# A change to a kernel

A Trainium2 kernel in raw Bass. Each change is traced through the code before it is run; then its result is given, and at the end why.

## The inputs

From the reference program:

~~~python
kernel_name = 'mk_decoder_preln_d1_seqx_r8_1c11e7'
~~~

The reference program's inputs, by name, type and shape:

~~~text
x: float32 [16, 256, 128]
ctx_1024: float32 [16, 1601, 128]
L0_attn_Wqkv: float32 [8, 24]
L0_attn_bqkv: float32 [24]
L0_attn_Wr: float32 [128, 128]
L0_attn_br: float32 [128]
L0_xattn_W: float32 [128, 128]
L0_xattn_b: float32 [128]
L0_ffn_gate_w: float32 [8, 128]
L0_ffn_gate_bias: float32 [8]
L0_ffn_w1: float32 [8, 256, 128]
L0_ffn_w2: float32 [8, 128, 256]
L0_ffn_w3: float32 [8, 256, 128]
L0_ffn_sw1: float32 [256, 128]
L0_ffn_sw2: float32 [128, 256]
L0_ffn_sw3: float32 [256, 128]
~~~

## The kernel

This version passes the check below. Parts that the changes do not touch are left out, as marked.

~~~python
from contextlib import ExitStack
import numpy as np
import concourse.bass as bass
from concourse import mybir
ALU = mybir.AluOpType
ACT = mybir.ActivationFunctionType
AX = mybir.AxisListType
F32 = mybir.dt.float32
F32R = mybir.dt.float32r
BF16 = mybir.dt.bfloat16
U32 = mybir.dt.uint32
P = 128
B, S, D = 16, 256, 128
T = S // P
NT = B * T
H = 16
HE = D // H
HA = 2
HG = H // HA
NG = 4
M = 1601
MB = M // P
MR = M - MB * P
MF = MB * P
NB = MB + 1
H0 = 7 * P
MF3 = H0 + 512
TAIL = M - MF3
HW = (H0, M - H0)
E = 8
INTER = 256
NE = E + 1
WS = NE * 2 * INTER // B
EPS = 1e-5
SCALE = float(1.0 / np.sqrt(np.float32(HE)))
NEG = -1.0e30
TERMS_Q = ((0, 3), (0, 2), (0, 1))
QROWS = 48
KROWS = 51
C_ID, C_MASK, C_U, C_ONE, C_CNT, C_BV, C_BR, C_BIAS, C_GB, C_IOTA, C_END = 0, 128, 256, 384, 512, 544, 672, 800, 804, 812, 820
def decoder_kernel(nc, x, ctx, ctxT, consts, wq, wk, wv, wr, wx, gate, w13, w2, out):
    with ExitStack() as stack:
        def sb(name, shape, dt=F32):
            return stack.enter_context(nc.sbuf_tensor(name, shape, dt))
        def sem(name):
            return stack.enter_context(nc.semaphore(name))
        ps = stack.enter_context(nc.psum_tensor("banks", [P, 8, 512], F32))
        dq = nc.dram_tensor("stack_parts", [2, HA, 3, P // HA, S], BF16).ap()
        dm = nc.dram_tensor("max_parts", [3, H, S], BF16).ap()
        cst = sb("cst", [P, C_END])
        ident_bf = sb("ident_bf", [P, P], BF16)
        mask_bf = sb("mask_bf", [P, NG, P], BF16)
        half = sb("half", [P, 2 * T])
        wq_sb, wk_sb, wv_sb = sb("wq_sb", [P, P]), sb("wk_sb", [P, P]), sb("wv_sb", [P, P])
        wr_sb, wx_sb = sb("wr_sb", [P, P]), sb("wx_sb", [P, P])
        gate_sb = sb("gate_sb", [P, E])
        w13_raw = sb("w13_raw", [P, NE, 2 * INTER])
        w13_hi = sb("w13_hi", [P, NE, 2 * INTER], F32R)
        w13_lo = sb("w13_lo", [P, NE, 2 * INTER], F32R)
        w2_sb = sb("w2_sb", [P, NE, INTER // P, D])
        ident = cst[:, C_ID:C_ID + P]
        upper = cst[:, C_U:C_U + P]
        ones = cst[:, C_ONE:C_ONE + P]
        xall = sb("xall", [P, NT, D])
        st = sb("st", [P, T, 6])
        mv = sb("mv", [P, T, 2])
        rstd = sb("rstd", [P, 2, T])
# ... lines 68 to 87 left out
        prob = [sb(f"prob{n}", [P, 3 * 512]) for n in range(2)]
# ... lines 89 to 100 left out
        xprob = [sb(f"xprob{n}", [P, 7 * P]) for n in range(2)]
# ... lines 102 to 104 left out
        s = {n: sem(n) for n in (
# ... lines 106 to 116 left out
            "half_done", "w2_in", "w13_hi_done", "w13_lo_done", "xt_sb", "xmin_done", "xdiff_done", "xc_done", "xw_step", "xden_done", "xw_done", "out_done")}
        def apart(eng, name, value):
            eng.wait_ge(s[name], value)
            eng.sem_inc(passed[eng.engine], 1)
        passed = {e.engine: sem(f"passed_{n}") for n, e in (("dve", nc.vector), ("pool", nc.gpsimd), ("sp", nc.sync))}
        def flat(b0, n):
            return ps[:].rearrange("p b n -> p (b n)")[:, b0 * 512:b0 * 512 + n]
        def heads4(c0):
            return [4 * c0 + c for c in range(4)]
        xn3, xn3T = sb("xn3", [P, D]), sb("xn3T", [P, P])
        x3_hi, x3_lo = sb("x3_hi", [P, P], F32R), sb("x3_lo", [P, P], F32R)
        lmax, esum, erec = sb("lmax", [P, 1]), sb("esum", [P, 1]), sb("erec", [P, 1])
        ex, sc, biased, top = sb("ex", [P, E]), sb("sc", [P, E]), sb("biased", [P, E]), sb("top", [P, 8])
        topi, topf, oh = sb("topi", [P, 8], U32), sb("topf", [P, 2]), sb("oh", [P, E])
        comb = sb("comb", [P, NE])
        hs = [sb(f"hs{n}", [P, INTER]) for n in range(2)]
        h = [sb(f"h{n}", [P, INTER]) for n in range(2)]
        hT = [sb(f"hT{n}", [P, INTER]) for n in range(2)]
        for n in ("ln3_stats", "ln3_aggr", "ln3_eps", "ln3_rstd", "xn3_done", "xn3T_ps", "xn3T_sb", "lg_ps", "lmax_done", "ex_done",
                  "rt", "comb_init", "comb_done", "xT_split", "up_ps", "silu_done", "h_done", "hT_ps", "hT_sb", "y_ps", "y_done"):
            s[n] = sem(n)
        def over_tiles(eng, tile):
            tile(0, False)
            with eng.Fori(1, NT) as k:
                tile(k, True)
        def moe_pe(pe):
            pe.wait_ge(s["w13_lo_done"], B)
            pe.wait_ge(s["w2_in"], 16)
            pe.wait_ge(s["x3_done"], 4 * B)
            pe.wait_ge(s["oT_sb"], 2 * B)
            def tile(k, later):
                pe.wait_ge(s["xn3_done"], k + 1)
                if later:
                    pe.wait_ge(s["y_done"], k)
                pe.transpose(ps[:, 0, 0:P], xn3[:], ident).then_inc(s["xn3T_ps"], 1)
                pe.wait_ge(s["xn3T_sb"], k + 1)
                pe.matmul(ps[:, 1, 0:E], lhsT=xn3T[:], rhs=gate_sb[:], start=True, stop=True).then_inc(s["lg_ps"], 1)
                pe.wait_ge(s["xT_split"], 2 * k + 2)
                def up(e):
                    if e >= 2:
                        pe.wait_ge(s["h_done"], NE * k + e - 1)
                        pe.wait_ge(s["silu_done"], NE * k + e - 1)
                    for n, (a, b) in enumerate(((x3_hi, w13_hi), (x3_hi, w13_lo), (x3_lo, w13_hi))):
                        mm = pe.matmul(ps[:, 2 + e % 2, :], lhsT=a[:], rhs=b[:, e, :], start=(n == 0), stop=(n == 2))
                    mm.then_inc(s["up_ps"], 1)
                up(0)
                for e in range(NE):
                    if e + 1 < NE:
                        up(e + 1)
                    pe.wait_ge(s["h_done"], NE * k + e + 1)
                    if e >= 2:
                        pe.wait_ge(s["hT_sb"], NE * k + e - 1)
                    for c in range(2):
                        mm = pe.transpose(ps[:, 4 + e % 2, c * P:(c + 1) * P], h[e % 2][:, c * P:(c + 1) * P], ident)
                    mm.then_inc(s["hT_ps"], 1)
                    pe.wait_ge(s["hT_sb"], NE * k + e + 1)
                    for c in range(2):
                        mm = pe.matmul(ps[:, 6, 0:D], lhsT=hT[e % 2][:, c * P:(c + 1) * P], rhs=w2_sb[:, e, c, :],
                                       start=(e == 0 and c == 0), stop=(e == NE - 1 and c == 1))
                mm.then_inc(s["y_ps"], 1)
            over_tiles(pe, tile)
        def moe_act(act):
            def tile(k, later):
                act.wait_ge(s["xn3T_ps"], k + 1)
                act.copy(xn3T[:], ps[:, 0, 0:P]).then_inc(s["xn3T_sb"], 1)
                act.wait_ge(s["lmax_done"], k + 1)
                act.activation(ex[:], ps[:, 1, 0:E], ACT.Exp, bias=lmax[:], accum_out=esum[:]).then_inc(s["ex_done"], 1)
                for e in range(NE):
                    act.wait_ge(s["up_ps"], NE * k + e + 1)
                    if e >= 2:
                        act.wait_ge(s["h_done"], NE * k + e - 1)
                    act.activation(hs[e % 2][:], ps[:, 2 + e % 2, 0:INTER], ACT.Silu).then_inc(s["silu_done"], 1)
                    act.wait_ge(s["hT_ps"], NE * k + e + 1)
                    act.copy(hT[e % 2][:], ps[:, 4 + e % 2, 0:INTER]).then_inc(s["hT_sb"], 1)
            over_tiles(act, tile)
        def moe_dve(dve):
            dve.memset(comb[:], 1.0).then_inc(s["comb_init"], 1)
            dve.wait_ge(s["comb_init"], 1)
            dve.wait_ge(s["x3_done"], 4 * B)
            def tile(k, later):
                if later:
                    apart(dve, "xn3_done", k)
                dve.bn_stats(st[:, 0, :], xall[:, bass.ds(k, 1), :]).then_inc(s["ln3_stats"], 1)
                apart(dve, "ln3_stats", k + 1)
                dve.bn_aggr(mv[:, 0, :], st[:, 0, :]).then_inc(s["ln3_aggr"], 1)
                dve.wait_ge(s["ln3_rstd"], k + 1)
                dve.tensor_scalar(xn3[:].unsqueeze(1), xall[:, bass.ds(k, 1), :], mv[:, 0, 0:1], rstd[:, 1, 0:1], ALU.subtract, ALU.mult
                                  ).then_inc(s["xn3_done"], 1)
                dve.wait_ge(s["lg_ps"], k + 1)
                dve.tensor_reduce(lmax[:], ps[:, 1, 0:E], AX.X, ALU.max, negate=True).then_inc(s["lmax_done"], 1)
                dve.wait_ge(s["ex_done"], k + 1)
                dve.reciprocal(erec[:], esum[:]).then_inc(s["rt"], 1)
                dve.wait_ge(s["rt"], 8 * k + 1)
                dve.tensor_scalar(sc[:], ex[:], erec[:], None, ALU.mult).then_inc(s["rt"], 1)
                dve.wait_ge(s["rt"], 8 * k + 2)
                dve.tensor_tensor(biased[:], sc[:], cst[:, C_GB:C_GB + E], ALU.add).then_inc(s["rt"], 1)
                apart(dve, "rt", 8 * k + 3)
                dve.max(top[:], biased[:]).then_inc(s["rt"], 1)
                apart(dve, "rt", 8 * k + 4)
                dve.max_index(topi[:], top[:], biased[:]).then_inc(s["rt"], 1)
                dve.wait_ge(s["rt"], 8 * k + 5)
                dve.tensor_copy(topf[:], topi[:, 0:2]).then_inc(s["rt"], 1)
                dve.wait_ge(s["rt"], 8 * k + 6)
                iota = cst[:, C_IOTA:C_IOTA + E]
                dve.tensor_scalar(oh[:], iota, topf[:, 0:1], None, ALU.is_equal).then_inc(s["rt"], 1)
                dve.wait_ge(s["rt"], 8 * k + 7)
                dve.scalar_tensor_tensor(oh[:], iota, topf[:, 1:2], oh[:], ALU.is_equal, ALU.add).then_inc(s["rt"], 1)
                dve.wait_ge(s["rt"], 8 * k + 8)
                if later:
                    dve.wait_ge(s["y_ps"], k)
                dve.tensor_tensor(comb[:, 0:E], oh[:], sc[:], ALU.mult).then_inc(s["comb_done"], 1)
                dve.wait_ge(s["comb_done"], k + 1)
                for e in range(NE):
                    dve.wait_ge(s["silu_done"], NE * k + e + 1)
                    if e >= 2:
                        dve.wait_ge(s["hT_ps"], NE * k + e - 1)
                    dve.scalar_tensor_tensor(h[e % 2][:], ps[:, 2 + e % 2, INTER:2 * INTER], comb[:, e:e + 1], hs[e % 2][:],
                                             ALU.mult, ALU.mult).then_inc(s["h_done"], 1)
                dve.wait_ge(s["y_ps"], k + 1)
                dve.tensor_tensor(xall[:, bass.ds(k, 1), :], ps[:, 6, 0:D].unsqueeze(1), xall[:, bass.ds(k, 1), :], ALU.add
                                  ).then_inc(s["y_done"], 1)
            over_tiles(dve, tile)
        def moe_pool(pool):
            pool.wait_ge(s["x3_done"], 4 * B)
            def tile(k, later):
                apart(pool, "ln3_aggr", k + 1)
                pool.tensor_scalar(rstd[:, 0, 0:1], mv[:, 0, 1:2], EPS, None, ALU.add).then_inc(s["ln3_eps"], 1)
                pool.wait_ge(s["ln3_eps"], k + 1)
                pool.tensor_tensor(rstd[:, 1, 0:1], rstd[:, 0, 0:1], half[:, 0:1], ALU.pow).then_inc(s["ln3_rstd"], 1)
                apart(pool, "xn3T_sb", k + 1)
                if later:
                    apart(pool, "y_ps", k)
                pool.tensor_copy(x3_hi[:], xn3T[:]).then_inc(s["xT_split"], 1)
                pool.wait_ge(s["xT_split"], 2 * k + 1)
                pool.tensor_tensor(x3_lo[:], xn3T[:], x3_hi[:].bitcast(F32), ALU.subtract).then_inc(s["xT_split"], 1)
            over_tiles(pool, tile)
        block = stack.enter_context(nc.Block())
        def batches(step):
            def run(eng):
                step(-1, False, False, True)
                step(0, True, False, True)
                with eng.Fori(1, B - 1) as i:
                    step(i, True, True, True)
                step(B - 1, True, True, False)
                step(B, False, True, False)
            return run
        UNITS = [(t, hf) for t in range(T) for hf in range(2)]
        @block.sync
        def _(sp):
            xt = x.rearrange("b (t p) d -> p (b t) d", p=P)
            sp.dma_start(xall[:, 0:2 * T, :], xt[:, 0:2 * T, :]).then_inc(s["x_first_in"], 16)
            sp.dma_start(cst[:], consts).then_inc(s["consts_in"], 16)
            for dst, src in ((wq_sb, wq), (wk_sb, wk), (wv_sb, wv), (wr_sb, wr), (wx_sb, wx), (gate_sb, gate)):
                sp.dma_start(dst[:], src).then_inc(s["weights_in"], 16)
            sp.dma_start(infoT[:], ctxT[0]).then_inc(s["infoT_in"], 16)
            sp.dma_start(xall[:, 2 * T:NT, :], xt[:, 2 * T:NT, :]).then_inc(s["x_in"], 16)
            sp.dma_start(w13_raw[:], w13.rearrange("e p n -> p e n")).then_inc(s["w13_in"], 16)
            sp.dma_start(w2_sb[:], w2).then_inc(s["w2_in"], 16)
            def step(i, new, old, nxt):
                if new and old:
                    apart(sp, "info_hi_done", 2 * i)
                    apart(sp, "info_lo_done", i)
                    sp.dma_start(infoT[:], ctxT[bass.ds(i, 1)].rearrange("o d m -> (o d) m")).then_inc(s["infoT_in"], 16)
                if new:
                    apart(sp, "msplit_step", 4 * i + 4)
                    sp.dma_start(dm.rearrange("c h t -> h c t"), mparts[:]).then_inc(s["mparts_out"], 16)
                    apart(sp, "mparts_out", 16 * i + 16)
                    for a in range(HA):
                        sp.dma_start(qst[64 * a + QROWS:64 * a + KROWS].rearrange("r g t -> r (g t)"),
                                     dm[:, a * HG:(a + 1) * HG, :].rearrange("c g t -> c (g t)")
                                     ).then_inc(s["mrows_in"], 16)
                if nxt:
                    apart(sp, "split_step", 4 * i + 8)
                    for z in range(2):
                        for a in range(HA):
                            sp.dma_start(dq[z, a].rearrange("c p t -> p c t"), parts[64 * a:64 * a + 64, :, z, :]
                                         ).then_inc(s["parts_out"], 16)
                    apart(sp, "parts_out", 64 * i + 128)
                if new:
                    if old:
                        apart(sp, "xpv_ps", 4 * i)
                    sp.dma_start(info[:, 0:MB, :], ctx[bass.ds(i, 1), 0:MF, :].rearrange("o (m p) d -> p (o m) d", p=P)
                                 ).then_inc(s["info_in"], 16)
                    sp.dma_start(info[0:MR, MB, :], ctx[bass.ds(i, 1), MF:M, :].rearrange("o p d -> (o p) d")
                                 ).then_inc(s["info_in"], 16)
                if nxt:
                    rows = dq.rearrange("z a c (e g) t -> z a (c e) (g t)", e=HE)
                    for a in range(HA):
                        if new:
                            apart(sp, "gamma_ps", 12 * i + 6 * a + 6)
                        r = 64 * a
                        for n in (3, 2, 1):
                            sp.dma_start(qst[r:r + n * HE].rearrange("r g t -> r (g t)"), rows[0, a, 0:n * HE]
                                         ).then_inc(s["stack_in"], 16)
                            for m in range(n):
                                sp.dma_start(kst[r + m * HE:r + (m + 1) * HE].rearrange("r g t -> r (g t)"),
                                             rows[1, a, (3 - n) * HE:(4 - n) * HE]).then_inc(s["stack_in"], 16)
                            r += n * HE
            batches(step)(sp)
            out_tiles = out.rearrange("b (t p) d -> p (b t) d", p=P)
            sp.wait_ge(s["y_done"], NT)
            sp.dma_start(out_tiles, xall[:]).then_inc(s["out_done"], 16)
            sp.wait_ge(s["out_done"], 16)
        @block.tensor
        def _(pe):
            pe.wait_ge(s["consts_in"], 16)
            pe.wait_ge(s["weights_in"], 16 * 6)
            pe.wait_ge(s["const_done"], 3)
            def step(i, new, old, nxt):
                j, f = i - 1, i + 1
                def alpha(u0, u1):
# ... lines 328 to 509 left out
        def _(act):
            act.wait_ge(s["consts_in"], 16)
            def step(i, new, old, nxt):
# ... lines 513 to 534 left out
                def cross_exp(u):
                    t, hf = UNITS[u]
                    act.wait_ge(s["xmax_done"], 4 * j + u + 1)
                    if u >= 2:
                        act.wait_ge(s["xt_ps"], 8 * j + 2 * u - 2)
                    act.activation(xprob[hf][:, 0:HW[hf]], flat(0, HW[hf]), ACT.Exp, bias=xmax[:, u:u + 1],
                                   accum_out=xsum[:, u:u + 1]).then_inc(s["xexp_done"], 1)
# ... lines 542 to 565 left out
                def p_exp(n):
                    for kind in range(3):
                        v = 3 * n + kind
                        act.wait_ge(s["gamma_ps"], 12 * i + v + 1)
                        if kind == 0 and n >= 2:
                            act.wait_ge(s["pv_ps"], NG * i + n - 1)
                        act.activation(prob[n % 2][:, kind * 512:(kind + 1) * 512], ps[:, 5 + v % 2, :], ACT.Exp, scale=SCALE
                                       ).then_inc(s["p_exp"], 1)
                if new:
                    p_exp(0)
                if old:
                    cross_copy(3)
                if new:
# ... lines 579 to 581 left out
                    if old:
                        act.wait_ge(s["xs_ps"], 4 * i)
                    act.copy(info_hi[:], infoT[:, 0:MF3]).then_inc(s["info_hi_done"], 1)
                    act.copy(info_tail[:], infoT[:, MF3:M]).then_inc(s["info_hi_done"], 1)
                    if not old:
                        act.wait_ge(s["w13_in"], 16)
                    w = w13_hi[:].rearrange("p e n -> p (e n)")
                    act.copy(w[:, bass.ds(i * WS, WS)], w13_raw[:].rearrange("p e n -> p (e n)")[:, bass.ds(i * WS, WS)]
# ... lines 590 to 593 left out
        def _(dve):
            dve.wait_ge(s["consts_in"], 16)
            dve.tensor_copy(ident_bf[:], ident).then_inc(s["const_done"], 1)
            dve.tensor_copy(mask_bf[:], cst[:, C_MASK:C_MASK + P].unsqueeze(1).to_broadcast([P, NG, P])).then_inc(s["const_done"], 1)
            dve.memset(vaug[:], 1.0)
            dve.memset(xprob[1][:], 0.0)
            dve.memset(kst[:], 1.0).then_inc(s["const_done"], 1)
            dve.wait_ge(s["const_done"], 3)
            def step(i, new, old, nxt):
                j, f = i - 1, i + 1
                def normalised(b, mvt, r, dst, rs, done):
                    dve.wait_ge(s[rs], b + 1)
                    for t in range(T):
                        dve.tensor_scalar(dst[:, t:t + 1, :], xall[:, bass.ds(2 * b + t, 1), :], mvt[:, t, 0:1], r[:, 1, t:t + 1],
                                          ALU.subtract, ALU.mult).then_inc(s[done], 1)
                def statistics(b, stt, mvt, stats, aggr):
                    for t in range(T):
                        dve.bn_stats(stt[:, t, :], xall[:, bass.ds(2 * b + t, 1), :]).then_inc(s[stats], 1)
                    apart(dve, stats, 2 * b + 2)
                    for t in range(T):
                        dve.bn_aggr(mvt[:, t, :], stt[:, t, :]).then_inc(s[aggr], 1)
# ... lines 615 to 628 left out
                def cross_max(u):
                    t, hf = UNITS[u]
                    dve.wait_ge(s["xs_ps"], 4 * j + u + 1)
                    dve.tensor_reduce(xmax[:, u:u + 1], flat(0, HW[hf]), AX.X, ALU.max, negate=True).then_inc(s["xmax_done"], 1)
                def three_parts(name, count, src, rest, dst):
                    dve.tensor_copy(dst[:, 0], src).then_inc(s[name], 1)
                    dve.wait_ge(s[name], 4 * count + 1)
                    dve.tensor_tensor(rest, src, dst[:, 0], ALU.subtract).then_inc(s[name], 1)
                    dve.wait_ge(s[name], 4 * count + 2)
                    dve.tensor_copy(dst[:, 1], rest).then_inc(s[name], 1)
                    dve.wait_ge(s[name], 4 * count + 3)
                    dve.tensor_tensor(dst[:, 2], rest, dst[:, 1], ALU.subtract).then_inc(s[name], 1)
# ... lines 641 to 729 left out
        def _(pool):
# ... lines 731 to 733 left out
            def inverse_deviation(b, mvt, r, aggr, eps, rs):
                apart(pool, aggr, 2 * b + 2)
                pool.tensor_scalar(r[:, 0, :], mvt[:, :, 1], EPS, None, ALU.add).then_inc(s[eps], 1)
                pool.wait_ge(s[eps], b + 1)
                pool.tensor_tensor(r[:, 1, :], r[:, 0, :], half[:, 0:T], ALU.pow).then_inc(s[rs], 1)
            def step(i, new, old, nxt):
                j, f = i - 1, i + 1
                if nxt:
                    inverse_deviation(f, mv, rstd, "ln1_aggr", "ln1_eps", "ln1_rstd")
                if old:
                    pool.wait_ge(s["rden_done"], j + 1)
                    pool.wait_ge(s["num_done"], j + 1)
                    pool.tensor_tensor(on[:].rearrange("p t (h e) -> p (t h) e", e=HE), num[:].rearrange("p t (h e) -> p (t h) e", e=HE),
                                       rden[:].rearrange("p t h -> p (t h)").unsqueeze(2).to_broadcast([P, T * H, HE]), ALU.mult
                                       ).then_inc(s["on_done"], 1)
                if old:
                    inverse_deviation(j, mv2, rstd2, "ln2_aggr", "ln2_eps", "ln2_rstd")
                if new:
                    pool.tensor_tensor(xb[:], xall[:, bass.ds(2 * i, T), :],
                                       cst[:, C_BR:C_BR + D].unsqueeze(1).to_broadcast([P, T, D]), ALU.add).then_inc(s["xb_done"], 1)
                if new:
                    pool.wait_ge(s["em_done"], i + 1)
                    pool.tensor_tensor(emc[:].rearrange("p t h -> p (t h)"), em[:].rearrange("p t h -> p (t h)"), cst[:, C_CNT:C_CNT + T * H],
                                       ALU.mult).then_inc(s["emc_done"], 1)
                    pool.wait_ge(s["sv_sb"], i + 1)
                    pool.tensor_tensor(emsv[:].rearrange("p t (h e) -> p (t h) e", e=HE), sv[:].rearrange("p t (h e) -> p (t h) e", e=HE),
                                       em[:].rearrange("p t h -> p (t h)").unsqueeze(2).to_broadcast([P, T * H, HE]), ALU.mult
                                       ).then_inc(s["emsv_done"], 1)
                if old:
                    pool.wait_ge(s["xmin_done"], j + 1)
                    n2 = xmax[:].rearrange("p (t f) -> p t f", f=2)
                    pool.tensor_tensor(xdiff[:].rearrange("p (t f) -> p t f", f=2), xmin[:].unsqueeze(2).to_broadcast([P, T, 2]), n2,
                                       ALU.subtract).then_inc(s["xdiff_done"], 1)
                    pool.wait_ge(s["xc_done"], j + 1)
                    pool.tensor_tensor(xcs[:], xc[:], xsum[:], ALU.mult).then_inc(s["xw_step"], 1)
                    pool.wait_ge(s["xw_step"], j + 1)
                    cs = xcs[:].rearrange("p (t f) -> p t f", f=2)
                    pool.tensor_tensor(xden[:], cs[:, :, 0], cs[:, :, 1], ALU.add).then_inc(s["xden_done"], 1)
                    pool.wait_ge(s["xrec_done"], j + 1)
                    pool.tensor_tensor(xw[:].rearrange("p (t f) -> p t f", f=2), xc[:].rearrange("p (t f) -> p t f", f=2),
                                       xrec[:].unsqueeze(2).to_broadcast([P, T, 2]), ALU.mult).then_inc(s["xw_done"], 1)
                if new:
                    for n in range(NG):
                        for kind in range(3):
                            apart(pool, "p_exp", 12 * i + 3 * n + kind + 1)
                            v = prob[n % 2][:, kind * 512:(kind + 1) * 512]
                            if kind < 2:
                                v = v.rearrange("p (c q) -> p c q", c=2)[:, :, 0:P]
                            else:
                                v = v.rearrange("p (c q) -> p c q", c=4)
                            pool.affine_select(out=v, in_=v, compare_op=ALU.is_gt, fill=0.0, base=0,
                                               pattern=[[0, 4 if kind == 2 else 2], [1, P]], channel_multiplier=-1
                                               ).then_inc(s["p_masked"], 1)
                    pool.wait_ge(s["info_hi_done"], 2 * i + 2)
                    pool.tensor_tensor(info_lo[:], infoT[:, 0:MF3], info_hi[:].bitcast(F32), ALU.subtract).then_inc(s["info_lo_done"], 1)
                    pool.wait_ge(s["w13_hi_done"], i + 1)
                    cols = bass.ds(i * WS, WS)
                    pool.tensor_tensor(w13_lo[:].rearrange("p e n -> p (e n)")[:, cols], w13_raw[:].rearrange("p e n -> p (e n)")[:, cols],
                                       w13_hi[:].rearrange("p e n -> p (e n)").bitcast(F32)[:, cols], ALU.subtract
                                       ).then_inc(s["w13_lo_done"], 1)
            batches(step)(pool)
            moe_pool(pool)
def constants(bv, br, bq, bk, bx, gate_bias):
# ... lines 797 to 808 left out
    c[:, C_IOTA:C_IOTA + E] = np.arange(E)
    return c
def kernel(**inputs):
    import concourse.bacc as bacc
    from concourse.bass_utils import run_bass_kernel_spmd
    a = {n: np.asarray(v) for n, v in inputs.items()}
    wqkv, bqkv = a["L0_attn_Wqkv"], a["L0_attn_bqkv"]
    heads = np.arange(H)
    wq, wk, wv = (np.zeros((P, P), np.float32) for _ in range(3))
    for h in heads:
        rows = slice(h * HE, (h + 1) * HE)
        col = (h // HG) * 64 + np.arange(HE) * HG + h % HG
        wq[rows, col] = wqkv[:, 0:HE]
        wk[rows, col] = wqkv[:, HE:2 * HE]
        wv[rows, rows] = wqkv[:, 2 * HE:]
    order = lambda b: np.tile(np.repeat(b, HG), HA)
    consts = constants(np.tile(bqkv[2 * HE:], H), a["L0_attn_br"], order(bqkv[0:HE]), order(bqkv[HE:2 * HE]), a["L0_xattn_b"],
                       a["L0_ffn_gate_bias"])
    w1 = np.concatenate([a["L0_ffn_w1"], a["L0_ffn_sw1"][None]])
    w3 = np.concatenate([a["L0_ffn_w3"], a["L0_ffn_sw3"][None]])
    w2 = np.concatenate([a["L0_ffn_w2"], a["L0_ffn_sw2"][None]])
    arrays = {
        "x": a["x"], "ctx": a["ctx_1024"], "ctxT": a["ctx_1024"].transpose(0, 2, 1), "consts": consts,
        "wq": wq, "wk": wk, "wv": wv, "wr": a["L0_attn_Wr"], "wx": a["L0_xattn_W"].T, "gate": a["L0_ffn_gate_w"].T,
        "w13": np.concatenate([w1, w3], axis=1).transpose(0, 2, 1),
        "w2": w2.reshape(NE, D, INTER // P, P).transpose(3, 0, 2, 1),
    }
    arrays = {f"in_{n}": np.ascontiguousarray(v) for n, v in arrays.items()}
    nc = bacc.Bacc("TRN2", target_bir_lowering=False, num_devices=1)
    args = [nc.dram_tensor(n, v.shape, mybir.dt.from_np(v.dtype), kind="ExternalInput").ap() for n, v in arrays.items()]
    out = nc.dram_tensor("out", (B, S, D), F32, kind="ExternalOutput").ap()
    decoder_kernel(nc, *args, out)
    r = run_bass_kernel_spmd(nc, [arrays], core_ids=[0])
    return r.results[0]["out"]
~~~

## The check

Each version is built for the chip and then run in the instruction-level simulator with its race detector on. The run must end, and the outputs must be finite and agree with the reference within bounds. A version can fail by a data race, a semaphore race, a deadlock, NaN or inf, wrong values, a read of memory that it has not written, or a refusal by the build. The simulator fills memory that was never written with NaN and refuses most reads of bytes that still belong to an earlier tile.

## Change 1, to the kernel above

~~~diff
--- before.py
+++ after.py
@@ -29,12 +29,14 @@
 HW = (H0, M - H0)
 E = 8
 INTER = 256
+GT = 4
+GN = GT * P
+NGR = NT // GT
 NE = E + 1
 WS = NE * 2 * INTER // B
 EPS = 1e-5
 SCALE = float(1.0 / np.sqrt(np.float32(HE)))
 NEG = -1.0e30
-TERMS_Q = ((0, 3), (0, 2), (0, 1))
 QROWS = 48
 KROWS = 51
 C_ID, C_MASK, C_U, C_ONE, C_CNT, C_BV, C_BR, C_BIAS, C_GB, C_IOTA, C_END = 0, 128, 256, 384, 512, 544, 672, 800, 804, 812, 820
@@ -54,7 +56,7 @@
         wq_sb, wk_sb, wv_sb = sb("wq_sb", [P, P]), sb("wk_sb", [P, P]), sb("wv_sb", [P, P])
         wr_sb, wx_sb = sb("wr_sb", [P, P]), sb("wx_sb", [P, P])
         gate_sb = sb("gate_sb", [P, E])
-        w13_raw = sb("w13_raw", [P, NE, 2 * INTER])
+        w13_raw = sb("w13_raw", [P, WS])
         w13_hi = sb("w13_hi", [P, NE, 2 * INTER], F32R)
         w13_lo = sb("w13_lo", [P, NE, 2 * INTER], F32R)
         w2_sb = sb("w2_sb", [P, NE, INTER // P, D])
@@ -121,135 +123,230 @@
         passed = {e.engine: sem(f"passed_{n}") for n, e in (("dve", nc.vector), ("pool", nc.gpsimd), ("sp", nc.sync))}
         def flat(b0, n):
             return ps[:].rearrange("p b n -> p (b n)")[:, b0 * 512:b0 * 512 + n]
-        def heads4(c0):
-            return [4 * c0 + c for c in range(4)]
-        xn3, xn3T = sb("xn3", [P, D]), sb("xn3T", [P, P])
-        x3_hi, x3_lo = sb("x3_hi", [P, P], F32R), sb("x3_lo", [P, P], F32R)
-        lmax, esum, erec = sb("lmax", [P, 1]), sb("esum", [P, 1]), sb("erec", [P, 1])
-        ex, sc, biased, top = sb("ex", [P, E]), sb("sc", [P, E]), sb("biased", [P, E]), sb("top", [P, 8])
-        topi, topf, oh = sb("topi", [P, 8], U32), sb("topf", [P, 2]), sb("oh", [P, E])
-        comb = sb("comb", [P, NE])
-        hs = [sb(f"hs{n}", [P, INTER]) for n in range(2)]
-        h = [sb(f"h{n}", [P, INTER]) for n in range(2)]
-        hT = [sb(f"hT{n}", [P, INTER]) for n in range(2)]
-        for n in ("ln3_stats", "ln3_aggr", "ln3_eps", "ln3_rstd", "xn3_done", "xn3T_ps", "xn3T_sb", "lg_ps", "lmax_done", "ex_done",
-                  "rt", "comb_init", "comb_done", "xT_split", "up_ps", "silu_done", "h_done", "hT_ps", "hT_sb", "y_ps", "y_done"):
+        xn3 = xprob[0][:, 0:GN].rearrange("p (t d) -> p t d", t=GT)
+        xn3T = xprob[1][:, 0:GN]
+        x3_hi, x3_lo = sb("x3_hi", [P, NT * P], F32R), sb("x3_lo", [P, NT * P], F32R)
+        st3, mv3, rstd3 = sb("st3", [P, GT, 6]), sb("mv3", [P, GT, 2]), sb("rstd3", [P, 2, GT])
+        logit, ex, sc, biased, eq, oh1, oh2, comb = (sb(n, [P, NT, E]) for n in
+                                                     ("logit", "ex", "sc", "biased", "eq", "oh1", "oh2", "comb"))
+        lmax, esum, erec, m1, i1, m2, i2 = (sb(n, [P, NT]) for n in ("lmax", "esum", "erec", "m1", "i1", "m2", "i2"))
+        comb_g = sb("comb_g", [P, GT, E])
+        sil = [prob[z][:, 2 * GN:3 * GN] for z in range(2)]
+        h = [[prob[n][:, z * GN:(z + 1) * GN] for z in range(2)] for n in range(2)]
+        for n in ("ln3_stats", "ln3_aggr", "ln3_eps", "ln3_rstd", "xn3_done", "xn3T_ps", "xn3T_sb", "x3_lo_done", "lg_ps", "lg_sb",
+                  "route", "ex_done", "comb_done", "comb_g_done",
+                  "up_ps", "silu_done", "h_done", "y_ps", "shared_done", "acc_done"):
             s[n] = sem(n)
-        def over_tiles(eng, tile):
-            tile(0, False)
-            with eng.Fori(1, NT) as k:
-                tile(k, True)
+        def shared_pass(step):
+            def run(eng):
+                step(-1, False, True, False)
+                step(0, True, True, False)
+                with eng.Fori(1, NGR - 1) as g:
+                    step(g, True, True, True)
+                step(NGR - 1, True, False, True)
+            return run
+        def routed_pass(eng, group):
+            group(0, False)
+            with eng.Fori(1, NGR) as g:
+                group(g, True)
         def moe_pe(pe):
             pe.wait_ge(s["w13_lo_done"], B)
             pe.wait_ge(s["w2_in"], 16)
             pe.wait_ge(s["x3_done"], 4 * B)
+            pe.wait_ge(s["xt_sb"], 8 * B)
             pe.wait_ge(s["oT_sb"], 2 * B)
-            def tile(k, later):
-                pe.wait_ge(s["xn3_done"], k + 1)
-                if later:
-                    pe.wait_ge(s["y_done"], k)
-                pe.transpose(ps[:, 0, 0:P], xn3[:], ident).then_inc(s["xn3T_ps"], 1)
-                pe.wait_ge(s["xn3T_sb"], k + 1)
-                pe.matmul(ps[:, 1, 0:E], lhsT=xn3T[:], rhs=gate_sb[:], start=True, stop=True).then_inc(s["lg_ps"], 1)
-                pe.wait_ge(s["xT_split"], 2 * k + 2)
-                def up(e):
-                    if e >= 2:
-                        pe.wait_ge(s["h_done"], NE * k + e - 1)
-                        pe.wait_ge(s["silu_done"], NE * k + e - 1)
-                    for n, (a, b) in enumerate(((x3_hi, w13_hi), (x3_hi, w13_lo), (x3_lo, w13_hi))):
-                        mm = pe.matmul(ps[:, 2 + e % 2, :], lhsT=a[:], rhs=b[:, e, :], start=(n == 0), stop=(n == 2))
+            pe.wait_ge(s["p_exp"], 12 * B)
+            def up(u, g, e, later):
+                for z in range(2):
+                    if later:
+                        pe.wait_ge(s["h_done"], 2 * u - 1 + z)
+                    for half_w in range(2):
+                        w = slice(half_w * INTER + z * P, half_w * INTER + (z + 1) * P)
+                        for n, (a, b) in enumerate(((w13_hi, x3_hi), (w13_lo, x3_hi), (w13_hi, x3_lo))):
+                            mm = pe.matmul(ps[:, 2 * z + half_w, :], lhsT=a[:, e, w], rhs=b[:, bass.ds(g * GN, GN)],
+                                           start=(n == 0), stop=(n == 2))
                     mm.then_inc(s["up_ps"], 1)
-                up(0)
-                for e in range(NE):
-                    if e + 1 < NE:
-                        up(e + 1)
-                    pe.wait_ge(s["h_done"], NE * k + e + 1)
-                    if e >= 2:
-                        pe.wait_ge(s["hT_sb"], NE * k + e - 1)
-                    for c in range(2):
-                        mm = pe.transpose(ps[:, 4 + e % 2, c * P:(c + 1) * P], h[e % 2][:, c * P:(c + 1) * P], ident)
-                    mm.then_inc(s["hT_ps"], 1)
-                    pe.wait_ge(s["hT_sb"], NE * k + e + 1)
-                    for c in range(2):
-                        mm = pe.matmul(ps[:, 6, 0:D], lhsT=hT[e % 2][:, c * P:(c + 1) * P], rhs=w2_sb[:, e, c, :],
-                                       start=(e == 0 and c == 0), stop=(e == NE - 1 and c == 1))
+            def down(u, e, n):
+                pe.wait_ge(s["h_done"], 2 * u + 2)
+                for t in range(GT):
+                    for z in range(2):
+                        mm = pe.matmul(ps[:, 6 + n, t * D:(t + 1) * D], lhsT=h[n][z][:, t * P:(t + 1) * P], rhs=w2_sb[:, e, z, :],
+                                       start=(z == 0), stop=(z == 1))
                 mm.then_inc(s["y_ps"], 1)
-            over_tiles(pe, tile)
+            def step(g, new, nxt, later):
+                f = g + 1
+                if new:
+                    pe.wait_ge(s["x3_lo_done"], g + 1)
+                    up(g, g, E, later)
+                if nxt:
+                    pe.wait_ge(s["xn3_done"], GT * f + GT)
+                    if new:
+                        pe.wait_ge(s["xn3T_sb"], 2 * f)
+                    for t in range(GT):
+                        mm = pe.transpose(ps[:, 4, t * P:(t + 1) * P], xn3[:, t, :], ident)
+                    mm.then_inc(s["xn3T_ps"], 1)
+                if new:
+                    if later:
+                        pe.wait_ge(s["shared_done"], g)
+                    down(g, E, 0)
+                if nxt:
+                    pe.wait_ge(s["xn3T_sb"], 2 * f + 2)
+                    if new:
+                        pe.wait_ge(s["lg_sb"], f)
+                    for t in range(GT):
+                        mm = pe.matmul(ps[:, 5, t * E:(t + 1) * E], lhsT=xn3T[:, t * P:(t + 1) * P], rhs=gate_sb[:],
+                                       start=True, stop=True)
+                    mm.then_inc(s["lg_ps"], 1)
+            shared_pass(step)(pe)
+            def group(g, later):
+                for e in range(E):
+                    r = E * g + e
+                    up(NGR + r, g, e, True)
+                    if e == 0 and later or e >= 3:
+                        pe.wait_ge(s["acc_done"], GT * (r - 2))
+                    elif later:
+                        pe.wait_ge(s["acc_done"], GT * (r - 2))
+                    elif e == 1:
+                        pe.wait_ge(s["shared_done"], NGR)
+                    if e or later:
+                        down(NGR + r - 1, (e - 1) % E, (e - 1) % 2)
+            routed_pass(pe, group)
+            pe.wait_ge(s["acc_done"], GT * (E * NGR - 2))
+            down(NGR + E * NGR - 1, E - 1, 1)
         def moe_act(act):
-            def tile(k, later):
-                act.wait_ge(s["xn3T_ps"], k + 1)
-                act.copy(xn3T[:], ps[:, 0, 0:P]).then_inc(s["xn3T_sb"], 1)
-                act.wait_ge(s["lmax_done"], k + 1)
-                act.activation(ex[:], ps[:, 1, 0:E], ACT.Exp, bias=lmax[:], accum_out=esum[:]).then_inc(s["ex_done"], 1)
-                for e in range(NE):
-                    act.wait_ge(s["up_ps"], NE * k + e + 1)
-                    if e >= 2:
-                        act.wait_ge(s["h_done"], NE * k + e - 1)
-                    act.activation(hs[e % 2][:], ps[:, 2 + e % 2, 0:INTER], ACT.Silu).then_inc(s["silu_done"], 1)
-                    act.wait_ge(s["hT_ps"], NE * k + e + 1)
-                    act.copy(hT[e % 2][:], ps[:, 4 + e % 2, 0:INTER]).then_inc(s["hT_sb"], 1)
-            over_tiles(act, tile)
+            def silu(u, later):
+                for z in range(2):
+                    act.wait_ge(s["up_ps"], 2 * u + z + 1)
+                    if later:
+                        act.wait_ge(s["h_done"], 2 * u - 1 + z)
+                    act.activation(sil[z], ps[:, 2 * z, :], ACT.Silu).then_inc(s["silu_done"], 1)
+            def step(g, new, nxt, later):
+                f = g + 1
+                if new:
+                    silu(g, later)
+                if nxt:
+                    act.wait_ge(s["xn3T_ps"], f + 1)
+                    if new:
+                        act.wait_ge(s["lg_ps"], f)
+                        act.wait_ge(s["x3_lo_done"], f)
+                    act.copy(xn3T, ps[:, 4, :]).then_inc(s["xn3T_sb"], 1)
+                    act.copy(x3_hi[:, bass.ds(f * GN, GN)], ps[:, 4, :]).then_inc(s["xn3T_sb"], 1)
+            act.wait_ge(s["pv_ps"], NG * B)
+            act.wait_ge(s["xt_ps"], 8 * B)
+            shared_pass(step)(act)
+            act.wait_ge(s["route"], 2)
+            act.activation(ex[:], biased[:], ACT.Exp).then_inc(s["ex_done"], 1)
+            def group(g, later):
+                for e in range(E):
+                    silu(NGR + E * g + e, True)
+            routed_pass(act, group)
         def moe_dve(dve):
-            dve.memset(comb[:], 1.0).then_inc(s["comb_init"], 1)
-            dve.wait_ge(s["comb_init"], 1)
-            dve.wait_ge(s["x3_done"], 4 * B)
-            def tile(k, later):
-                if later:
-                    apart(dve, "xn3_done", k)
-                dve.bn_stats(st[:, 0, :], xall[:, bass.ds(k, 1), :]).then_inc(s["ln3_stats"], 1)
-                apart(dve, "ln3_stats", k + 1)
-                dve.bn_aggr(mv[:, 0, :], st[:, 0, :]).then_inc(s["ln3_aggr"], 1)
-                dve.wait_ge(s["ln3_rstd"], k + 1)
-                dve.tensor_scalar(xn3[:].unsqueeze(1), xall[:, bass.ds(k, 1), :], mv[:, 0, 0:1], rstd[:, 1, 0:1], ALU.subtract, ALU.mult
-                                  ).then_inc(s["xn3_done"], 1)
-                dve.wait_ge(s["lg_ps"], k + 1)
-                dve.tensor_reduce(lmax[:], ps[:, 1, 0:E], AX.X, ALU.max, negate=True).then_inc(s["lmax_done"], 1)
-                dve.wait_ge(s["ex_done"], k + 1)
-                dve.reciprocal(erec[:], esum[:]).then_inc(s["rt"], 1)
-                dve.wait_ge(s["rt"], 8 * k + 1)
-                dve.tensor_scalar(sc[:], ex[:], erec[:], None, ALU.mult).then_inc(s["rt"], 1)
-                dve.wait_ge(s["rt"], 8 * k + 2)
-                dve.tensor_tensor(biased[:], sc[:], cst[:, C_GB:C_GB + E], ALU.add).then_inc(s["rt"], 1)
-                apart(dve, "rt", 8 * k + 3)
-                dve.max(top[:], biased[:]).then_inc(s["rt"], 1)
-                apart(dve, "rt", 8 * k + 4)
-                dve.max_index(topi[:], top[:], biased[:]).then_inc(s["rt"], 1)
-                dve.wait_ge(s["rt"], 8 * k + 5)
-                dve.tensor_copy(topf[:], topi[:, 0:2]).then_inc(s["rt"], 1)
-                dve.wait_ge(s["rt"], 8 * k + 6)
-                iota = cst[:, C_IOTA:C_IOTA + E]
-                dve.tensor_scalar(oh[:], iota, topf[:, 0:1], None, ALU.is_equal).then_inc(s["rt"], 1)
-                dve.wait_ge(s["rt"], 8 * k + 7)
-                dve.scalar_tensor_tensor(oh[:], iota, topf[:, 1:2], oh[:], ALU.is_equal, ALU.add).then_inc(s["rt"], 1)
-                dve.wait_ge(s["rt"], 8 * k + 8)
-                if later:
-                    dve.wait_ge(s["y_ps"], k)
-                dve.tensor_tensor(comb[:, 0:E], oh[:], sc[:], ALU.mult).then_inc(s["comb_done"], 1)
-                dve.wait_ge(s["comb_done"], k + 1)
-                for e in range(NE):
-                    dve.wait_ge(s["silu_done"], NE * k + e + 1)
-                    if e >= 2:
-                        dve.wait_ge(s["hT_ps"], NE * k + e - 1)
-                    dve.scalar_tensor_tensor(h[e % 2][:], ps[:, 2 + e % 2, INTER:2 * INTER], comb[:, e:e + 1], hs[e % 2][:],
-                                             ALU.mult, ALU.mult).then_inc(s["h_done"], 1)
-                dve.wait_ge(s["y_ps"], k + 1)
-                dve.tensor_tensor(xall[:, bass.ds(k, 1), :], ps[:, 6, 0:D].unsqueeze(1), xall[:, bass.ds(k, 1), :], ALU.add
-                                  ).then_inc(s["y_done"], 1)
-            over_tiles(dve, tile)
+            dve.wait_ge(s["xt_ps"], 8 * B)
+            apart(dve, "x3_done", 4 * B)
+            def hidden(u, n, read):
+                if read is not None:
+                    dve.wait_ge(s["y_ps"], read)
+                for z in range(2):
+                    dve.wait_ge(s["silu_done"], 2 * u + z + 1)
+                    dve.tensor_tensor(h[n][z], ps[:, 2 * z + 1, :], sil[z], ALU.mult).then_inc(s["h_done"], 1)
+            def step(g, new, nxt, later):
+                f = g + 1
+                if new:
+                    hidden(g, 0, g if later else None)
+                if nxt:
+                    if new:
+                        apart(dve, "xn3_done", GT * f)
+                    for t in range(GT):
+                        dve.bn_stats(st3[:, t, :], xall[:, bass.ds(GT * f + t, 1), :]).then_inc(s["ln3_stats"], 1)
+                    apart(dve, "ln3_stats", GT * f + GT)
+                    for t in range(GT):
+                        dve.bn_aggr(mv3[:, t, :], st3[:, t, :]).then_inc(s["ln3_aggr"], 1)
+                if nxt:
+                    dve.wait_ge(s["ln3_rstd"], f + 1)
+                    if new:
+                        dve.wait_ge(s["xn3T_ps"], f)
+                    for t in range(GT):
+                        dve.tensor_scalar(xn3[:, t:t + 1, :], xall[:, bass.ds(GT * f + t, 1), :], mv3[:, t, 0:1], rstd3[:, 1, t:t + 1],
+                                          ALU.subtract, ALU.mult).then_inc(s["xn3_done"], 1)
+                if new:
+                    dve.wait_ge(s["y_ps"], g + 1)
+                    xg = xall[:, bass.ds(GT * g, GT), :]
+                    dve.tensor_tensor(xg, ps[:, 6, :].rearrange("p (t d) -> p t d", t=GT), xg, ALU.add).then_inc(s["shared_done"], 1)
+                if nxt:
+                    dve.wait_ge(s["lg_ps"], f + 1)
+                    dve.tensor_copy(logit[:, bass.ds(GT * f, GT), :], ps[:, 5, 0:GT * E].rearrange("p (t e) -> p t e", t=GT)
+                                    ).then_inc(s["lg_sb"], 1)
+            shared_pass(step)(dve)
+            count = iter(range(1, 100))
+            def route(ins):
+                ins.then_inc(s["route"], 1)
+                dve.wait_ge(s["route"], next(count))
+            def wide(v):
+                return v[:].unsqueeze(2).to_broadcast([P, NT, E])
+            def by_expert(c0):
+                return cst[:, c0:c0 + E].unsqueeze(1).to_broadcast([P, NT, E])
+            dve.wait_ge(s["lg_sb"], NGR)
+            route(dve.tensor_reduce(lmax[:], logit[:], AX.X, ALU.max))
+            dve.tensor_tensor(biased[:], logit[:], wide(lmax), ALU.subtract).then_inc(s["route"], 1)
+            next(count)
+            dve.wait_ge(s["ex_done"], 1)
+            route(dve.tensor_reduce(esum[:], ex[:], AX.X, ALU.add))
+            route(dve.reciprocal(erec[:], esum[:]))
+            route(dve.tensor_tensor(sc[:], ex[:], wide(erec), ALU.mult))
+            route(dve.tensor_tensor(biased[:], sc[:], by_expert(C_GB), ALU.add))
+            for m, ind, oh in ((m1, i1, oh1), (m2, i2, oh2)):
+                route(dve.tensor_reduce(m[:], biased[:], AX.X, ALU.max))
+                route(dve.tensor_tensor(eq[:], biased[:], wide(m), ALU.is_equal))
+                route(dve.tensor_tensor(eq[:], eq[:], by_expert(C_IOTA), ALU.mult))
+                route(dve.tensor_reduce(ind[:], eq[:], AX.X, ALU.max))
+                route(dve.tensor_tensor(oh[:], by_expert(C_IOTA), wide(ind), ALU.is_equal))
+                if oh is oh1:
+                    route(dve.scalar_tensor_tensor(biased[:], oh1[:], NEG, biased[:], ALU.mult, ALU.add))
+            route(dve.tensor_tensor(oh2[:], oh1[:], oh2[:], ALU.add))
+            dve.tensor_tensor(comb[:], oh2[:], sc[:], ALU.mult).then_inc(s["comb_done"], 1)
+            def add(g, e):
+                r = E * g + e
+                dve.wait_ge(s["y_ps"], NGR + r + 1)
+                for t in range(GT):
+                    xt = xall[:, bass.ds(GT * g + t, 1), :]
+                    dve.scalar_tensor_tensor(xt, ps[:, 6 + e % 2, t * D:(t + 1) * D].unsqueeze(1), comb_g[:, t, e:e + 1], xt,
+                                             ALU.mult, ALU.add).then_inc(s["acc_done"], 1)
+            def group(g, later):
+                for e in range(E):
+                    r = E * g + e
+                    first = not later and e == 0
+                    hidden(NGR + r, e % 2, NGR if first else NGR + r - 1)
+                    if e:
+                        if e >= 2:
+                            dve.wait_ge(s["acc_done"], GT * (r - 1))
+                        else:
+                            dve.wait_ge(s["comb_g_done"], g + 1)
+                        add(g, e - 1)
+                    elif later:
+                        dve.wait_ge(s["acc_done"], GT * (r - 1))
+                        add(g - 1, E - 1)
+                    if e == 0:
+                        if later:
+                            dve.wait_ge(s["acc_done"], GT * r)
+                        else:
+                            dve.wait_ge(s["comb_done"], 1)
+                        dve.tensor_copy(comb_g[:], comb[:, bass.ds(GT * g, GT), :]).then_inc(s["comb_g_done"], 1)
+            routed_pass(dve, group)
+            dve.wait_ge(s["acc_done"], GT * (E * NGR - 1))
+            add(NGR - 1, E - 1)
         def moe_pool(pool):
-            pool.wait_ge(s["x3_done"], 4 * B)
-            def tile(k, later):
-                apart(pool, "ln3_aggr", k + 1)
-                pool.tensor_scalar(rstd[:, 0, 0:1], mv[:, 0, 1:2], EPS, None, ALU.add).then_inc(s["ln3_eps"], 1)
-                pool.wait_ge(s["ln3_eps"], k + 1)
-                pool.tensor_tensor(rstd[:, 1, 0:1], rstd[:, 0, 0:1], half[:, 0:1], ALU.pow).then_inc(s["ln3_rstd"], 1)
-                apart(pool, "xn3T_sb", k + 1)
-                if later:
-                    apart(pool, "y_ps", k)
-                pool.tensor_copy(x3_hi[:], xn3T[:]).then_inc(s["xT_split"], 1)
-                pool.wait_ge(s["xT_split"], 2 * k + 1)
-                pool.tensor_tensor(x3_lo[:], xn3T[:], x3_hi[:].bitcast(F32), ALU.subtract).then_inc(s["xT_split"], 1)
-            over_tiles(pool, tile)
+            def step(g, new, nxt, later):
+                f = g + 1
+                if nxt:
+                    apart(pool, "ln3_aggr", GT * f + GT)
+                    pool.tensor_scalar(rstd3[:, 0, :], mv3[:, :, 1], EPS, None, ALU.add).then_inc(s["ln3_eps"], 1)
+                    pool.wait_ge(s["ln3_eps"], f + 1)
+                    pool.tensor_tensor(rstd3[:, 1, :], rstd3[:, 0, :], half[:], ALU.pow).then_inc(s["ln3_rstd"], 1)
+                    pool.wait_ge(s["xn3T_sb"], 2 * f + 2)
+                    cols = bass.ds(f * GN, GN)
+                    pool.tensor_tensor(x3_lo[:, cols], xn3T, x3_hi[:].bitcast(F32)[:, cols], ALU.subtract
+                                       ).then_inc(s["x3_lo_done"], 1)
+            shared_pass(step)(pool)
         block = stack.enter_context(nc.Block())
         def batches(step):
             def run(eng):
@@ -270,7 +367,6 @@
                 sp.dma_start(dst[:], src).then_inc(s["weights_in"], 16)
             sp.dma_start(infoT[:], ctxT[0]).then_inc(s["infoT_in"], 16)
             sp.dma_start(xall[:, 2 * T:NT, :], xt[:, 2 * T:NT, :]).then_inc(s["x_in"], 16)
-            sp.dma_start(w13_raw[:], w13.rearrange("e p n -> p e n")).then_inc(s["w13_in"], 16)
             sp.dma_start(w2_sb[:], w2).then_inc(s["w2_in"], 16)
             def step(i, new, old, nxt):
                 if new and old:
@@ -278,6 +374,9 @@
                     apart(sp, "info_lo_done", i)
                     sp.dma_start(infoT[:], ctxT[bass.ds(i, 1)].rearrange("o d m -> (o d) m")).then_inc(s["infoT_in"], 16)
                 if new:
+                    if old:
+                        apart(sp, "w13_lo_done", i)
+                    sp.dma_start(w13_raw[:], w13[bass.ds(i, 1)].rearrange("o p n -> (o p) n")).then_inc(s["w13_in"], 16)
                     apart(sp, "msplit_step", 4 * i + 4)
                     sp.dma_start(dm.rearrange("c h t -> h c t"), mparts[:]).then_inc(s["mparts_out"], 16)
                     apart(sp, "mparts_out", 16 * i + 16)
@@ -314,9 +413,10 @@
                             r += n * HE
             batches(step)(sp)
             out_tiles = out.rearrange("b (t p) d -> p (b t) d", p=P)
-            sp.wait_ge(s["y_done"], NT)
-            sp.dma_start(out_tiles, xall[:]).then_inc(s["out_done"], 16)
-            sp.wait_ge(s["out_done"], 16)
+            with sp.Fori(0, NGR) as g:
+                apart(sp, "acc_done", GT * E * g + GT * E)
+                sp.dma_start(out_tiles[:, bass.ds(GT * g, GT), :], xall[:, bass.ds(GT * g, GT), :]).then_inc(s["out_done"], 16)
+            sp.wait_ge(s["out_done"], 16 * NGR)
         @block.tensor
         def _(pe):
             pe.wait_ge(s["consts_in"], 16)
@@ -583,10 +683,9 @@
                         act.wait_ge(s["xs_ps"], 4 * i)
                     act.copy(info_hi[:], infoT[:, 0:MF3]).then_inc(s["info_hi_done"], 1)
                     act.copy(info_tail[:], infoT[:, MF3:M]).then_inc(s["info_hi_done"], 1)
-                    if not old:
-                        act.wait_ge(s["w13_in"], 16)
+                    act.wait_ge(s["w13_in"], 16 * i + 16)
                     w = w13_hi[:].rearrange("p e n -> p (e n)")
-                    act.copy(w[:, bass.ds(i * WS, WS)], w13_raw[:].rearrange("p e n -> p (e n)")[:, bass.ds(i * WS, WS)]
+                    act.copy(w[:, bass.ds(i * WS, WS)], w13_raw[:]
                              ).then_inc(s["w13_hi_done"], 1)
             batches(step)(act)
             moe_act(act)
@@ -788,7 +887,7 @@
                     pool.tensor_tensor(info_lo[:], infoT[:, 0:MF3], info_hi[:].bitcast(F32), ALU.subtract).then_inc(s["info_lo_done"], 1)
                     pool.wait_ge(s["w13_hi_done"], i + 1)
                     cols = bass.ds(i * WS, WS)
-                    pool.tensor_tensor(w13_lo[:].rearrange("p e n -> p (e n)")[:, cols], w13_raw[:].rearrange("p e n -> p (e n)")[:, cols],
+                    pool.tensor_tensor(w13_lo[:].rearrange("p e n -> p (e n)")[:, cols], w13_raw[:],
                                        w13_hi[:].rearrange("p e n -> p (e n)").bitcast(F32)[:, cols], ALU.subtract
                                        ).then_inc(s["w13_lo_done"], 1)
             batches(step)(pool)
@@ -806,7 +905,7 @@
     c[:, C_BR:C_BR + D] = br
     c[:, C_BIAS], c[:, C_BIAS + 1], c[:, C_BIAS + 2] = bq, bk, bx
     c[:, C_GB:C_GB + E] = gate_bias
-    c[:, C_IOTA:C_IOTA + E] = np.arange(E)
+    c[:, C_IOTA:C_IOTA + E] = E - np.arange(E)
     return c
 def kernel(**inputs):
     import concourse.bacc as bacc
@@ -830,7 +929,7 @@
     arrays = {
         "x": a["x"], "ctx": a["ctx_1024"], "ctxT": a["ctx_1024"].transpose(0, 2, 1), "consts": consts,
         "wq": wq, "wk": wk, "wv": wv, "wr": a["L0_attn_Wr"], "wx": a["L0_xattn_W"].T, "gate": a["L0_ffn_gate_w"].T,
-        "w13": np.concatenate([w1, w3], axis=1).transpose(0, 2, 1),
+        "w13": np.concatenate([w1, w3], axis=1).reshape(B, WS, P).transpose(0, 2, 1),
         "w2": w2.reshape(NE, D, INTER // P, P).transpose(3, 0, 2, 1),
     }
     arrays = {f"in_{n}": np.ascontiguousarray(v) for n, v in arrays.items()}
~~~

### Trace

1. Hunks in order.
- Constants: `GT=4`, `GN=512`, `NGR=8`; `TERMS_Q` and `heads4` go.
- `w13_raw` shrinks to [P, 288].
- MoE buffers: `xn3`/`xn3T` alias `xprob[0]`/`xprob[1]`, `sil` and `h` alias `prob`; `x3_hi`/`x3_lo` hold all 4096 columns; routing tiles are [P, 32, 8]; semaphores are renamed.
- MoE programs of PE, ACT, DVE, Pool: a shared pass of 8 groups, then 64 routed units. Banks 0-3 up, 4 transpose, 5 logits, 6-7 down.
- SP: one w13 slice per batch, one output DMA per group.
- ACT/Pool batch step: w13 slice reads.
- Host: iota becomes 8..1, w13 is reshaped.

2. w13 slices. 9*512 = 4608 = 16*288, so `reshape(B, WS, P)` holds, and slice i has flat columns 288i onward, the columns `bass.ds(i * WS, WS)` writes. Can DMA i overwrite slice i-1 too early? `apart(sp, "w13_lo_done", i)` follows Pool's last read, which followed `w13_hi_done`. ACT waits 16i+16: 16 at i=0, 128 at i=7, 256 at i=15. Only one DMA is in flight on that semaphore. Pool's wait for `w13_hi_done` i+1 covers arrival. For this DMA SP at step i needs only step i-1's work, so no cycle.

3. Space. Freed: 17280 (w13_raw), 2048 (old xn3 to x3_lo), 6144 (hs, h, hT), about 250 small; near 25.7 KB. Added: 32768 for x3, 8192 for eight routing tiles, 896, 288; about 42.1 KB. Growth is about 16.4 KB. The printed buffers sum to about 132 KB per partition. Some allocations are left out; the total cannot be formed exactly, but the visible shapes of some of the remaining ones (infoT, info, info_hi, info_lo, qst, kst, parts) add some 36 KB.

4. Aliases. Does anything of attention still use `xprob` or `prob`? `xprob` is read by the transposes behind `xt_ps`; ACT and DVE both wait for `xt_ps` 8*B = 128 before writing. `prob` is read behind `pv_ps`; ACT waits NG*B = 64 before Silu, and DVE writes `h` only after `silu_done`, which carries the order. In columns, h occupies 0:1024 and sil 1024:1536, disjoint. `xprob` is 896 wide, so 512 fits.

5. Shared pass, f=0 (step -1). DVE: bn_stats to 4, aggr to 4; Pool waits 4, computes rstd3 with `half[:]` [P,4] against [P,4]; DVE writes xn3 to `xn3_done` 4; PE waits 4 and transposes into bank 4; ACT waits `xn3T_ps` 1 and copies twice, `xn3T_sb` 2; Pool waits 2 and writes x3_lo; PE waits 2, logits into bank 5; DVE copies after `lg_ps` 1. No wait is left unmet.

6. Step 0. PE waits `x3_lo_done` 1, up(0) without a h_done wait, then `xn3_done` 8. DVE finishes hidden(0) first, needing only silu, then makes f=1. PE waits `xn3T_sb` 2 before rewriting bank 4, and `h_done` 2 before down. DVE waits `y_ps` 1 after its xn3 work, already posted by PE order. ACT rewrites xn3T after `lg_ps` 1 and `x3_lo_done` 1, both readers. DVE rewrites xn3 after `xn3T_ps` 1. mv3 is rewritten after `xn3_done` 4; rstd3 after ln3_aggr, itself behind that wait. Middle g=4: up waits h_done 7 and 8, hidden waits y_ps 4, down waits shared_done 4. Last g=7: y_ps 8, and no nxt part. All match.

7. Is xall written by the shared add while xn3's tensor_scalar still reads? Step g waits `xn3_done` 4(g+1), covering group g. At g=7 that wait is absent, yet PE's transpose waited `xn3_done` 32 before posting the `y_ps` 8 that DVE awaits. Closed.

8. Up banks. PE writes 2z and 2z+1 after h_done 2u-1+z. Unit u-1 ends its z=0 at 2u-1 and z=1 at 2u, and each implies Silu's read of bank 2z finished. ACT reads bank 2z and DVE bank 2z+1, in different banks. Each half accumulates in its own bank, so `start` clears no other sum.

9. Down banks. Four t groups share one bank, each with `start=(z == 0)`. The Trainium skill's PSUM page says a start clears bits of the whole bank, not data; each group is closed before the next starts, so no partial sum is lost. A matmul output of 512 columns fits one bank.

10. Routed pass. At r, PE does up(r), then down(r-1). Bank 6+(r-1)%2 was last read by add(r-3), so acc_done 4(r-2) is needed: r=3 gives 4, r=8 gives 24, the tail 248. At r=1, bank 6 has shared_done 8; r=2 writes bank 7 for the first time in this part. h[r%2] was read by down(r-2), y_ps = 8+r-1; r=0 uses 8. Right.

11. Is the RAW on xall from shared add to add(0,0) ordered, DVE to DVE? The Vector page warns that the queue alone is not enough. add(0,0) waits `y_ps` 9; PE posts it after `wait_ge(s["shared_done"], NGR)`. Closed. Later adds wait 4(r-1), all previous adds. e=1 waits only comb_g_done g+1: for g≥1 that copy followed acc_done 4r of e=0. Good.

12. Cycle check: DVE unit r needs silu(r), up(r), h_done of r-1, and y_ps of down(r-2); PE's down(r-1) needs adds through r-3. Every edge goes to earlier work. ACT's Exp waits route 2, which DVE gives before ex_done; PE's up(8) does not hinder.

13. Routing counts: lmax 1, biased 2 with `next(count)` consumed, esum waits 3, and so on. Ties: iota 8..1, maximum of eq*iota is the first maximum, equality restores its one-hot. NEG masks the first; oh2 gets both. comb = both * sc, the old formula. Softmax subtracts the un-negated lmax. `comb_done` is waited before the copy. Operands start at partition 0; add has one PSUM input.

14. Matmul roles: lhsT = w13 [D, 128], rhs = x [D, 512] gives hidden by token; down uses h as lhsT with w2[:, e, z]. half_w 0 goes to Silu, 1 multiplies. Correct. The shared expert has no weight, as comb's 1.0 did.

15. Output: acc_done 32g+32 is exactly group g's last add; the final wait is 128 for eight DMAs, a full total. bn_stats and DMA waits use `apart`.

16. Left out: alpha, values, gamma, cross_values and others. Their last reads of banks 4 and 7, and any use of `heads4` or `TERMS_Q`, cannot be seen. PE's added `xt_sb` 128 and `p_exp` 192 cover ACT readers of the banks it reuses.

17. Weighing: no fault follows from the printed lines. The riskiest new access is add(0,0)'s read of xall after the shared add, closed by PE's `pe.wait_ge(s["shared_done"], NGR)`. The forecast is a pass, with residual risk in the left-out bank users.

Verdict before the run: it passes the check (chance of passing: 84 in 100).

### Result

The version passed the check.

## Why change 1 passed

A near version deadlocked:

~~~text
DeadlockException: Deadlock detected!
simulate(): machine quiescent with 7 timeline(s) still parked — deadlock:
  Core 0: DVE waits for PE, PE waits for DVE.
  The program has branches, so an instruction said to be still to come may never run.
  Core 0: DVE is stuck at I-2841 (TensorTensor, kernel.py:267): y_ps (Sem208) is 0 and must be >= 1. PE I-1213 (Matmult, kernel.py:173) would add 1, but comes 12 instructions after I-1200, where PE is stuck; 18 more instructions would add to it.
[cut]
~~~

From that version to this one:

~~~diff
--- before.py
+++ after.py
@@ -262,8 +262,4 @@
                     for t in range(GT):
                         dve.bn_aggr(mv3[:, t, :], st3[:, t, :]).then_inc(s["ln3_aggr"], 1)
-                if new:
-                    dve.wait_ge(s["y_ps"], g + 1)
-                    xg = xall[:, bass.ds(GT * g, GT), :]
-                    dve.tensor_tensor(xg, ps[:, 6, :].rearrange("p (t d) -> p t d", t=GT), xg, ALU.add).then_inc(s["shared_done"], 1)
                 if nxt:
                     dve.wait_ge(s["ln3_rstd"], f + 1)
@@ -273,4 +269,9 @@
                         dve.tensor_scalar(xn3[:, t:t + 1, :], xall[:, bass.ds(GT * f + t, 1), :], mv3[:, t, 0:1], rstd3[:, 1, t:t + 1],
                                           ALU.subtract, ALU.mult).then_inc(s["xn3_done"], 1)
+                if new:
+                    dve.wait_ge(s["y_ps"], g + 1)
+                    xg = xall[:, bass.ds(GT * g, GT), :]
+                    dve.tensor_tensor(xg, ps[:, 6, :].rearrange("p (t d) -> p t d", t=GT), xg, ALU.add).then_inc(s["shared_done"], 1)
+                if nxt:
                     dve.wait_ge(s["lg_ps"], f + 1)
                     dve.tensor_copy(logit[:, bass.ds(GT * f, GT), :], ps[:, 5, 0:GT * E].rearrange("p (t e) -> p t e", t=GT)
~~~

The easiest place to break is DVE's order inside one shared-pass step. In `step(0, True, True, False)` PE issues `up(0, ...)`, then waits `pe.wait_ge(s["xn3_done"], GT * f + GT)`, which is 8. Only after the four transposes of group 1 does it reach `down(g, E, 0)`, which raises `y_ps` to 1. So DVE must finish xn3 for group 1 before it waits for group 0's down product.

This version keeps that order: the four `tensor_scalar` writes of `xn3_done` come first, and `dve.wait_ge(s["y_ps"], g + 1)` follows.

The near version had that wait and the shared add before the `if nxt:` block that writes xn3. `xn3_done` then stays at 4, PE never passes its wait for 8, and `y_ps` stays at 0. The message shows DVE stuck at a TensorTensor needing `y_ps` >= 1, and the matmul that would add 1 still to come behind the instruction where PE is stuck. PE's own semaphore is in the cut part, but the message says that PE waits for DVE. Of PE's waits in this step before that matmul only `h_done` and `xn3_done` are raised by DVE, and DVE has already raised `h_done` to 2 in `hidden`, so it is `xn3_done`.

The rule comes from the code and the message: each engine follows its own stream, so two streams that each wait for the other's later increment stop. The logit copy stays after the add, which agrees with PE, where `lg_ps` follows `down`.

On a chip. No chip run of this version is shown, and a pass in the simulator leaves that open.

The trace in hindsight. The forecast was right. Step 6 decided it: it set PE's `xn3_done` 8 before `down` and DVE's `y_ps` 1 after its xn3 work.

These three statements are false. Step 1 gives Pool the 64 routed units too, but `moe_pool` ends after `shared_pass(step)(pool)`; only PE, ACT and DVE call `routed_pass`. In step 6, `y_ps` 1 is "already posted by PE order": `xn3_done` 8 only releases PE, which posts `y_ps` 1 after four transposes and `down(0)`, so DVE may still have to wait. In step 15, "DMA waits use `apart`": the final `sp.wait_ge(s["out_done"], 16 * NGR)` is plain, as is ACT's wait on `w13_in`.

Step 3's 36 KB rested on left-out allocations, step 4's last readers and step 16's bank users on left-out lines. The pass settles, for the build and simulator, the space and those orderings.

To carry over. When a software-pipelined step is reordered on one engine, write the waits and increments of both engines in program order for the first step that does old and new work together. Check that no wait stands before the increment which releases the other engine towards the awaited one.
